# A change to a kernel

A Trainium2 kernel in Tile for eight cores. Each change is traced through the code before it is run; then its result is given, and at the end why.

## The inputs

From the reference program:

~~~python
kernel_name = 'mk_recurrent_d1_jaxref_r2_e43003'
_drawn_inputs = setup_float32
def setup_float32(seed: int=0):
    np.random.seed(seed)
    _w = jnp.asarray
    def _L0_attn_setup():
        import jax, jax.numpy as jnp
        import numpy as np
        B, C, L = (64, 256, 2048)
        key = jax.random.key(0)
        x = jax.random.normal(key, (B, C, L), dtype=jnp.float32)
        return {'x': x}
    _L0_attn_in = _L0_attn_setup()
    def _L0_ffn_setup():
        import jax, jax.numpy as jnp
        import numpy as np
        def sparsemax(z):
            E = z.shape[-1]
            z_sorted = -jnp.sort(-z, axis=-1)
            z_cum = jnp.cumsum(z_sorted, axis=-1)
            k = jnp.arange(1, E + 1, dtype=z.dtype)
            support = 1.0 + k * z_sorted > z_cum
            k_z = jnp.sum(support, axis=-1, keepdims=True)
            tau_sum = jnp.take_along_axis(z_cum, k_z.astype(jnp.int32) - 1, axis=-1)
            tau = (tau_sum - 1.0) / k_z.astype(z.dtype)
            return jnp.maximum(z - tau, 0.0)
        key = jax.random.key(0)
        ks = jax.random.split(key, 6)
        B, S, D_IN, D_OUT, E, R = (8, 1024, 2048, 2048, 8, 16)
        x = jax.random.normal(ks[0], (B, S, D_IN), dtype=jnp.float32)
        W_base = jax.random.normal(ks[1], (D_OUT, D_IN), dtype=jnp.float32) * D_IN ** (-0.5)
        b_base = jax.random.normal(ks[2], (D_OUT,), dtype=jnp.float32) * 0.01
        W_router = jax.random.normal(ks[3], (E, D_IN), dtype=jnp.float32) * D_IN ** (-0.5)
        b_router = jnp.zeros((E,), dtype=jnp.float32)
        lora_A = jax.random.normal(ks[4], (E, D_IN, R), dtype=jnp.float32) * D_IN ** (-0.5)
        lora_B = jnp.zeros((E, R, D_OUT), dtype=jnp.float32)
        return {'x': x, 'W_base': W_base, 'b_base': b_base, 'W_router': W_router, 'b_router': b_router, 'lora_A': lora_A, 'lora_B': lora_B}
    _L0_ffn_in = _L0_ffn_setup()
    _d = {'L0_attn_x': _L0_attn_in['x'], 'L0_ffn_W_base': _L0_ffn_in['W_base'], 'L0_ffn_b_base': _L0_ffn_in['b_base'], 'L0_ffn_W_router': _L0_ffn_in['W_router'], 'L0_ffn_b_router': _L0_ffn_in['b_router'], 'L0_ffn_lora_A': _L0_ffn_in['lora_A'], 'L0_ffn_lora_B': _L0_ffn_in['lora_B']}
    _x0 = _d['L0_attn_x']
    _d['L0_attn_x'] = jax.random.normal(jax.random.fold_in(jax.random.key(0), 1), (2, 2048, 2048), dtype=_x0.dtype)
    del _x0
    return _d
def setup_float32(seed=0):
    import zlib
    import numpy as np
    out = dict(_drawn_inputs(seed))
    spreads = {'L0_ffn_b_router': (0.0, 0.658), 'L0_ffn_lora_B': (0.0, 0.1)}
    factors = {'L0_ffn_b_base': 8.0}
    for name, (base, spread) in spreads.items():
        noise = np.random.default_rng([zlib.crc32(name.encode()), seed]).standard_normal(out[name].shape)
        drawn = base * np.exp(spread * noise) if base else spread * noise
        out[name] = jnp.asarray(drawn.astype(out[name].dtype))
    for name, factor in factors.items():
        out[name] = (out[name] * factor).astype(out[name].dtype)
    return out
def setup_inputs():
    return {k: jnp.asarray(v).astype(jnp.bfloat16) for k, v in setup_float32(0).items()}
~~~

## The kernel

This version passes the check below.

~~~python
from concourse import mybir, bass
from concourse.libnrt import PhysicalAddress, get_dma_mask_from_physical, logical_to_physical_core_id
BF = mybir.dt.bfloat16
F32 = mybir.dt.float32
I32 = mybir.dt.int32
ACT = mybir.ActivationFunctionType
ALU = mybir.AluOpType
AX = mybir.AxisListType
ET = mybir.EngineType
P = 128
D = 2048
KT = 16
NQ = 4
QW = 512
JW = 64
NT = 4
E = 8
R = 16
EPS = 1e-5
def input_shard_spec():
    return {"L0_attn_x": (None, ("core_a", "core_b", "hbm"), None)}
def kernel(tc, ins, outs):
    nc = tc.nc
    x_d = ins["L0_attn_x"]
    W_d = ins["L0_ffn_W_base"]
    b_d = ins["L0_ffn_b_base"]
    Wr_d = ins["L0_ffn_W_router"]
    br_d = ins["L0_ffn_b_router"]
    A_d = ins["L0_ffn_lora_A"]
    B_d = ins["L0_ffn_lora_B"]
    out = outs[0]
    out_v = out.rearrange("n (r ct p) (q c) -> n ct q p r c", r=8, ct=2, q=NQ)
    groups = [list(range(8))]
    class Pinned:
        def __init__(self, engine):
            self._engine = engine
        def __getattr__(self, name):
            call = getattr(self._engine, name)
            def issue(*args, **kwargs):
                return tc.keep_in_program_order(call(*args, **kwargs))
            return issue
    V, S, T, G, L = Pinned(nc.vector), Pinned(nc.scalar), Pinned(nc.tensor), Pinned(nc.gpsimd), Pinned(nc.sync)
    def last_on(engine):
        return next(i for i in reversed(nc.cur_bb.bb.instructions) if i.engine == engine)
    def gate(ins, dep):
        tc.add_manual_dep(
            ins.ins, dep.ins.name,
            mybir.DependencyInfo(mybir.DependencyClass.Sync, mybir.DependencyReason.DATA), reason="load order",
        )
    with (
        tc.sbuf_pool(name="const", bufs=1) as cp,
        tc.sbuf_pool(name="big", bufs=1) as big,
        tc.sbuf_pool(name="work", bufs=4) as wk,
        tc.sbuf_pool(name="small", bufs=1) as sm,
        tc.psum_pool(name="pt", bufs=2) as pt_pool,
        tc.psum_pool(name="ph", bufs=1) as ph_pool,
        tc.psum_pool(name="pg", bufs=1) as pg_pool,
        tc.psum_pool(name="pm", bufs=4) as pm_pool,
        tc.tile_pool(name="dram", bufs=1, space=bass.MemoryType.DRAM) as dp,
    ):
        idb = cp.tile([P, P], BF, name="idb")
        G.memset(idb[:], 1.0)
        G.affine_select(
            out=idb[:], in_=idb[:], pattern=[[-1, P]], base=0, channel_multiplier=1,
            compare_op=ALU.is_equal, fill=0.0,
        )
        idf = cp.tile([P, P], F32, name="idf")
        G.memset(idf[:], 1.0)
        G.affine_select(
            out=idf[:], in_=idf[:], pattern=[[-1, P]], base=0, channel_multiplier=1,
            compare_op=ALU.is_equal, fill=0.0,
        )
        nhalf = sm.tile([P, 1], F32, name="nhalf")
        G.memset(nhalf[:], -0.5)
        ones1 = sm.tile([P, 1], BF, name="ones1")
        V.memset(ones1[:], 1.0)
        smask = sm.tile([P, NT, E], F32, name="smask")
        V.memset(smask[:], 1.0)
        V.memset(smask[:, :, 0:1], 0.0)
        invk = sm.tile([P, NT, E], F32, name="invk")
        for e in range(E):
            V.memset(invk[:, :, e:e + 1], 1.0 / (e + 1))
        ones_r = sm.tile([1, P], BF, name="ones_r")
        V.memset(ones_r[:], 1.0)
        warm = sm.tile([P, 1], F32, name="warm")
        V.memset(warm[:], 0.0)
        epsq = sm.tile([P, 1], F32, name="epsq")
        V.memset(epsq[:], 0.25 * EPS)
        wz = sm.tile([P, QW], BF, name="wz")
        V.memset(wz[:], 0.0)
        pwarm = pg_pool.tile([P, QW], F32, name="pg")
        def spin(count):
            for _ in range(count):
                T.matmul(pwarm[:], wz[:, 0:P], wz[:], start=True, stop=True)
        sts = [sm.tile([P, 4, 6], F32, name=f"st{t}") for t in range(NT)]
        for t in (1, 2, 3):
            V.memset(sts[t][:, 3, 0:1], 512.0)
        ORDER = [0, 2, 1, 3]
        stage = big.tile([P, 2, D], BF, name="stage")
        land = big.tile([P, 3 * D], BF, name="land")
        w_nat = [stage[0:JW, 0, :], stage[0:JW, 1, :], land[0:JW, 2 * D:], land[JW:P, 2 * D:]]
        x_sb = [big.tile([P, D], BF, name=f"x{t}") for t in range(NT)]
        def load_x(q, t):
            n, ct = divmod(t, 2)
            return q.dma_start(out=x_sb[t][:], in_=x_d[n, ct * P:(ct + 1) * P, :])
        def load_w(eng, pid, q):
            return eng.dma_start(out=w_nat[q], in_=W_d[bass.ds(pid * JW + q * QW, JW), :])
        for h in range(2):
            L.dma_start(out=x_sb[0][:, h * 1024:(h + 1) * 1024], in_=x_d[0, 0:P, h * 1024:(h + 1) * 1024])
        apid = nc.scalar.partition_id()
        load_w(S, apid, 0)
        load_w(S, apid, 1)
        load_x(S, 2)
        S.activation(warm[:], warm[:], ACT.Abs_reciprocal_sqrt, bias=epsq[:], scale=0.25)
        pid = nc.sync.partition_id()
        a_nat = land[:, 0:D].rearrange("p (e k r) -> p e k r", e=E, k=KT)
        r_nat = sm.tile([P, E, KT], BF, name="r_nat")
        br_bc = sm.tile([P, E], BF, name="br_bc")
        wsend = [big.tile([P, KT, JW], BF, name=f"wsend{q}") for q in range(NQ)]
        wT = [big.tile([P, 8, KT, JW], BF, name=f"wT{q}") for q in range(NQ)]
        g_sb = sm.tile([P, 2 * KT], F32, name="g_sb")
        gall = sm.tile([P, 8, 2 * KT], F32, name="gall")
        NSB = 2
        rdr = [dp.tile([7, P, QW], BF, name=f"rdr{i}") for i in range(3)]
        rsb = [big.tile([P, 7, QW], BF, name=f"rsb{i}") for i in range(NSB)]
        xn = [big.tile([P, D], BF, name=f"xn{t}") for t in range(NT)]
        xT = big.tile([P, KT, NT * P], BF, name="xT")
        mvs = [sm.tile([P, 2], F32, name=f"mv{t}") for t in range(NT)]
        rst = [sm.tile([P, 1], F32, name=f"rst{t}") for t in range(NT)]
        sums = [sm.tile([P, 2], F32, name=f"sums{t}") for t in range(NT)]
        negm = [sm.tile([P, 1], F32, name=f"negm{t}") for t in range(NT)]
        def transposes(src):
            ps = [pt_pool.tile([P, 8, P], BF, name="pt") for half in range(2)]
            for half in range(2):
                for kk in range(8):
                    T.transpose(ps[half][:, kk, :], src[:, half * 8 + kk, :], idb[:])
            return ps
        def w_transpose(q, k0, k1, pool, name):
            ps = pool.tile([P, k1 - k0, JW], BF, name=name)
            src = w_nat[q].rearrange("p (d k) -> p k d", k=KT)
            for k in range(k0, k1):
                T.transpose(ps[:, k - k0, :], src[:, k, :], idb[0:JW, 0:JW])
            return ps
        def w_transpose23(half):
            src = land[:, 2 * D:].rearrange("p (d k) -> p k d", k=KT)
            ps = pt_pool.tile([P, 8, P], BF, name="pt")
            for kk in range(8):
                T.transpose(ps[:, kk, :], src[:, half * 8 + kk, :], idb[:])
            return ps
        def w_evac23(ps):
            for half in range(2):
                for q in (2, 3):
                    S.mul(wsend[q][:, half * 8:(half + 1) * 8, :], ps[half][:, :, (q - 2) * JW:(q - 1) * JW], 0.5)
        def w_evac(q, ps, base, cuts):
            for k0, k1 in zip(cuts, cuts[1:]):
                ev = S.mul(wsend[q][:, k0:k1, :], ps[:, k0 - base:k1 - base, :], 0.5)
            return ev
        def x_transpose(t):
            return transposes(xn[t][:].rearrange("p (d k) -> p k d", k=KT))
        def x_evac(t, ps, half, eng, k0=0, k1=8):
            dst = xT[:, half * 8 + k0:half * 8 + k1, t * P:(t + 1) * P]
            if eng is V:
                V.tensor_copy(out=dst, in_=ps[half][:, k0:k1, :])
            else:
                S.copy(out=dst, in_=ps[half][:, k0:k1, :])
        def bn(t, c):
            V.bn_stats(out=sts[t][:, c, :], in_=x_sb[t][:, c * 512:(c + 1) * 512])
        def bn_end(t, triples=8):
            V.bn_aggr(out=mvs[t][:], in_=sts[t][:].rearrange("p a b -> p (a b)")[:, 0:triples * 3])
            V.tensor_scalar(out=rst[t][:], in0=mvs[t][:, 1:2], scalar1=0.25, scalar2=0.25 * EPS, op0=ALU.mult, op1=ALU.add)
        def act_sum(t):
            S.activation(xn[t][:], x_sb[t][:], ACT.Copy, accum_out=sums[t][:, 0:1])
            S.mul(negm[t][:], sums[t][:, 0:1], -1.0 / D)
        def act_sq(t):
            S.activation(xn[t][:], x_sb[t][:], ACT.Square, bias=negm[t][:], accum_out=sums[t][:, 1:2])
        def act_end(t):
            V.tensor_scalar(out=mvs[t][:, 0:1], in0=negm[t][:], scalar1=-1.0, scalar2=None, op0=ALU.mult)
            V.tensor_scalar(out=rst[t][:], in0=sums[t][:, 1:2], scalar1=0.25 / D, scalar2=0.25 * EPS, op0=ALU.mult, op1=ALU.add)
        def rpow(t):
            G.tensor_tensor(out=rst[t][:], in0=rst[t][:], in1=nhalf[:], op=ALU.pow)
        def act_bn(t, c):
            cs = slice(c * 512, (c + 1) * 512)
            S.activation(xn[t][:, cs], x_sb[t][:, cs], ACT.Copy, scale=-1.0 / 512, accum_out=negm[t][:])
            S.activation(xn[t][:, cs], x_sb[t][:, cs], ACT.Square, bias=negm[t][:], accum_out=sts[t][:, c, 2:3])
            S.mul(sts[t][:, c, 1:2], negm[t][:], -1.0)
        def bn_end_act(t, triples=8):
            V.bn_aggr(out=mvs[t][:], in_=sts[t][:].rearrange("p a b -> p (a b)")[:, 0:triples * 3])
            S.activation(rst[t][:], mvs[t][:, 1:2], ACT.Abs_reciprocal_sqrt, bias=epsq[:], scale=0.25)
        def norm(t):
            for k in (slice(0, 8), slice(8, KT)):
                V.tensor_scalar(
                    out=xn[t][:].rearrange("p (d k) -> p d k", k=KT)[:, :, k], in0=x_sb[t][:].rearrange("p (d k) -> p d k", k=KT)[:, :, k],
                    scalar1=mvs[t][:, 0:1], scalar2=rst[t][:], op0=ALU.subtract, op1=ALU.mult,
                )
        h_sb = sm.tile([P, NT, E * R], F32, name="h_sb")
        z = sm.tile([P, NT, E], F32, name="z")
        zs = sm.tile([P, NT, E], F32, name="zs")
        zc = sm.tile([P, NT, E], F32, name="zc")
        tau = sm.tile([P, NT], F32, name="tau")
        wgt = sm.tile([P, NT, E], F32, name="wgt")
        hw = sm.tile([P, NT, E * R], BF, name="hw")
        hwT = cp.tile([P, NT, P], BF, name="hwT")
        acomb = cp.tile([P, KT, E * R + E], BF, name="acomb")
        def make_acomb():
            V.tensor_scalar(
                out=acomb[:, :, 0:E * R].rearrange("p k (e r) -> p k e r", e=E),
                in0=a_nat.rearrange("p e k r -> p k e r"), scalar1=0.5, scalar2=None, op0=ALU.mult,
            )
            V.tensor_scalar(
                out=acomb[:, :, E * R:], in0=r_nat[:].rearrange("p e k -> p k e"), scalar1=0.5, scalar2=None, op0=ALU.mult,
            )
        def lora_a(j):
            t = ORDER[j]
            ps = pg_pool.tile([P, E * R + E], F32, name="pg") if j == 1 else ph_pool.tile([P, E * R + E], F32, name="ph")
            for k in range(KT):
                T.matmul(ps[:], xT[:, k, t * P:(t + 1) * P], acomb[:, k, :], start=(k == 0), stop=(k == KT - 1))
            return ps
        def lora_evac(j, ps):
            V.tensor_copy(out=h_sb[:, j, :], in_=ps[:, 0:E * R])
            V.tensor_tensor(out=z[:, j, :], in0=ps[:, E * R:], in1=br_bc[:], op=ALU.add)
        def sparsemax(j0, j1):
            m = j1 - j0
            for j in range(j0, j1):
                V.max(out=zs[:, j, :], in_=z[:, j, :])
            sl = slice(j0, j1)
            V.tensor_tensor_scan(
                out=zc[:, sl].rearrange("p t e -> p (t e)"), data0=smask[:, sl].rearrange("p t e -> p (t e)"),
                data1=zs[:, sl].rearrange("p t e -> p (t e)"), initial=0.0, op0=ALU.mult, op1=ALU.add,
            )
            V.scalar_tensor_tensor(out=zc[:, sl], in0=zc[:, sl], scalar=-1.0, in1=invk[:, sl], op0=ALU.add, op1=ALU.mult)
            V.tensor_reduce(out=tau[:, sl], in_=zc[:, sl], axis=AX.X, op=ALU.max)
            V.tensor_tensor(out=wgt[:, sl], in0=z[:, sl], in1=tau[:, sl].unsqueeze(2).broadcast_to([P, m, E]), op=ALU.subtract)
            V.tensor_scalar(out=wgt[:, sl], in0=wgt[:, sl], scalar1=0.0, scalar2=None, op0=ALU.max)
            V.tensor_tensor(
                out=hw[:, sl].rearrange("p t (e r) -> p (t e) r", e=E),
                in0=h_sb[:, sl].rearrange("p t (e r) -> p (t e) r", e=E),
                in1=wgt[:, sl].rearrange("p t e -> p (t e)").unsqueeze(2).broadcast_to([P, m * E, R]),
                op=ALU.mult,
            )
        def hw_transpose(j0, j1):
            psh = pt_pool.tile([P, NT, P], BF, name="pt")
            for j in range(j0, j1):
                T.transpose(psh[:, j, :], hw[:, j, :], idb[:])
            V.tensor_copy(out=hwT[:, j0:j1], in_=psh[:, j0:j1, :])
        Dt = [big.tile([P, D], BF, name=f"D{ct}") for ct in range(2)]
        prods = {}
        def diff(ct):
            V.tensor_tensor(out=Dt[ct][:], in0=xn[2 + ct][:], in1=xn[ct][:], op=ALU.subtract)
        def prod(n, ct):
            prods[n, ct] = stage[:, n, :] if ct == 0 else land[:, n * D:(n + 1) * D]
            V.tensor_tensor(out=prods[n, ct], in0=xn[n * 2 + ct][:], in1=Dt[ct][:], op=ALU.mult)
        def main_w(ps, q, t, k0, k1, r0=0, r1=8, first=True):
            for k in range(k0, k1):
                T.matmul(
                    ps[:, r0 * JW:r1 * JW].rearrange("p (r j) -> p r j", r=r1 - r0), xT[:, k, t * P:(t + 1) * P],
                    wT[q][:, r0:r1, k, :], start=first and k == 0, stop=False,
                )
        def main_b(ps, q, t, r0=0, r1=8):
            T.matmul(
                ps[:, r0 * JW:r1 * JW], hwT[:, ORDER.index(t), :], B_sb[:, q * QW + r0 * JW:q * QW + r1 * JW],
                start=False, stop=True,
            )
        def pm():
            return pm_pool.tile([P, QW], F32, name="pm")
        def silu(ps, q, c0=0, c1=QW):
            f = wk.tile([P, QW], F32, name="f", bufs=3)
            V.tensor_tensor(out=f[:, c0:c1], in0=ps[:, c0:c1], in1=b_bc[:, q * QW + c0:q * QW + c1], op=ALU.add)
            g = wk.tile([P, QW], BF, name="g", bufs=5)
            S.activation(g[:, c0:c1], f[:, c0:c1], ACT.Silu)
            return g
        tsrc = [sm.tile([KT, 2], F32, name=f"tsrc{q}") for q in range(NQ)]
        tok = [sm.tile([KT, 8, 2], F32, name=f"tok{q}") for q in range(NQ)]
        qv = sm.tile([KT, 2, P], BF, name="qv")
        def q_bcast(q):
            qb = wk.tile([P, 2, QW], BF, name="qb", bufs=1)
            for n in range(2):
                ps = pt_pool.tile([P, QW], F32, name="pt")
                for kk in range(4):
                    T.matmul(ps[:, kk * P:(kk + 1) * P], idb[0:KT, q * 4 + kk:q * 4 + kk + 1].broadcast_to([KT, P]), qv[:, n, :], start=True, stop=True)
                S.copy(out=qb[:, n, :], in_=ps[:])
            return qb
        def make_s(q, t, qb):
            n, ct = divmod(t, 2)
            cs = slice(q * QW, (q + 1) * QW)
            pr = wk.tile([P, QW], BF, name="pr", bufs=2)
            V.tensor_tensor(out=pr[:], in0=qb[:, n, :], in1=Dt[ct][:, cs], op=ALU.mult)
            V.tensor_tensor(out=xn[t][:, cs], in0=xn[t][:, cs], in1=pr[:], op=ALU.add)
        def flat(q):
            return wT[q][:].rearrange("p r k j -> p (r k j)")
        def landing(i):
            q, j = divmod(i, NT)
            if q == 0:
                if j < 2:
                    return rsb[j], rsb[j][:]
                return rdr[j - 2], rdr[j - 2][:].rearrange("r p c -> p r c")
            half = j % 2
            if j < 2:
                return wT[q - 1], flat(q - 1)[:, half * 4096:half * 4096 + 7 * QW].rearrange("p (r c) -> p r c", r=7)
            if q == 3:
                return wT[0], flat(0)[:, half * 4096:half * 4096 + 7 * QW].rearrange("p (r c) -> p r c", r=7)
            if q == 2:
                return rsb[half], rsb[half][:]
            if half == 0:
                return land, land[:, 0:7 * QW].rearrange("p (r c) -> p r c", r=7)
            return rdr[2], rdr[2][:].rearrange("r p c -> p r c")
        sent = []
        def finish(cc, slots, q, t, g, c0=0, c1=QW, dest=None, local=None):
            n, ct = divmod(t, 2)
            part = c1 - c0 < QW
            o = wk.tile([P, QW // 2], BF, name="oh", bufs=6) if part else wk.tile([P, QW], BF, name="o", bufs=3)
            oc, cs = slice(c0, c1), slice(q * QW + c0, q * QW + c1)
            V.tensor_tensor(out=o[:], in0=g[:, oc], in1=xn[t][:, cs], op=ALU.mult)
            done = V.tensor_tensor(out=o[:], in0=o[:], in1=x_sb[t][:, cs], op=ALU.add)
            view = landing(q * NT + ORDER.index(t))[1][:, :, oc] if dest is None else dest
            cuts = {1: [1, 8], 2: [1, 7, 8], 3: [1, 3, 7, 8]}[len(slots)]
            parts = list(zip(cuts, cuts[1:], [cc.sems[i] for i in slots]))
            for arm in tc.SwitchCoreId([ET.Pool, ET.SP], n=128):
                r = arm.logical % 8
                root = PhysicalAddress.from_phys(logical_to_physical_core_id(arm.logical - r, arm.node_id_4))
                if r:
                    mask = get_dma_mask_from_physical(arm.pa.phys, root.phys)
                    low, c = 0, 0
                    for bit in range(16):
                        if mask >> bit & 1 and c < 8:
                            low |= 1 << bit
                            c += 1
                    cc.remote_dma(view[:, r - 1, :], o[:], remote_sem=next(s for lo, hi, s in parts if lo <= r < hi), pid=root.pnc, routing_id=root.rid, dma_engine_mask=low, local_sem=local)
                    if local is not None:
                        if o not in sent:
                            sent.append(o)
                        if len(slots) == 2:
                            cc.wait_inc(local, len(sent) * 8, acquire_for_writing=[b[:] for b in sent])
                else:
                    nc.sync.dma_start(out=out_v[n, ct, q, :, 0, oc], in_=o[:])
                    for lo, hi, arrived in parts:
                        cc.wait_inc(arrived, (hi - lo) * 8, acquire=[view[:, lo - 1:hi - 1, :]])
                        nc.sync.dma_start(out=out_v[n, ct, q, :, lo:hi, oc], in_=view[:, lo - 1:hi - 1, :])
            return done
        with tc.collective(
            replica_groups=groups,
            shared_outs=[b[:] for b in wT + rdr + rsb + tok + [gall, land]],
            sems=15,
        ) as cc:
            W0, W1, W23, G_SEM, CREDIT, TILE, LOCAL = (0, 2, 3, 4), 1, 14, 5, 6, 10, 13
            SLOT = [
                ((0,), (2,), (3,), (4,)), ((G_SEM,), (TILE,), (TILE + 1,), (TILE + 2,)),
                ((0,), (2,), (W1,), (CREDIT,)), ((G_SEM,),),
            ]
            SLOT_HALF = [(TILE,), (TILE + 1,), (3,), (4,), (CREDIT + 1, CREDIT + 2), (0, 2, TILE + 2)]
            def credit(q, release):
                for b in release:
                    V.memset(b, 0.0)
                V.memset(tsrc[q][:], 0.0)
                sem = cc.sems[CREDIT + q]
                with tc.issue_after(last_on(ET.Pool)):
                    inc = cc.remote_dma_broadcast_einops(tok[q][:], tsrc[q][:], remote_sem=sem, repeat="R p f -> S p R f")
                return sem, inc, tok[q]
            def take(c):
                cc.wait_inc(c[0], c[1], acquire=[c[2][:]], block_collective=True)
            owed = {}
            def gather(dst, src, sem, buf, wait=True):
                with tc.issue_after(last_on(ET.Pool)):
                    inc = cc.remote_dma_broadcast_einops(dst, src, remote_sem=sem, repeat="R p f -> S p R f")
                owed[sem] = owed.get(sem, 0) + inc
                if wait:
                    cc.wait_inc(sem, owed[sem], acquire=[buf])
            def gather_w(q, k0=0, k1=KT, sem=None, wait=False):
                dst = wT[q][:, :, k0:k1, :]
                gather(
                    dst.rearrange("p r k j -> p r (k j)"), wsend[q][:, k0:k1, :].rearrange("p k j -> p (k j)"),
                    cc.sems[sem], dst, wait,
                )
            spin(7)
            wa = w_transpose(0, 0, 4, pt_pool, "pt")
            wb = w_transpose(0, 4, KT, pt_pool, "pt")
            w_evac(0, wa, 0, (0, 4))
            for c in range(4):
                bn(0, c)
            bn_end_act(0)
            w_ev = w_evac(0, wb, 4, (4, 8, KT))
            for i in range(4):
                gather_w(0, i * 4, i * 4 + 4, W0[i], wait=True)
            b_bc = cp.tile([P, D], BF, name="b_bc")
            B_sb = cp.tile([P, D], BF, name="B_sb")
            gate(load_x(L, 1), w_ev)
            L.dma_start(out=a_nat, in_=A_d.rearrange("e (p k) r -> p e k r", p=P))
            L.dma_start(out=r_nat[:], in_=Wr_d.rearrange("e (p k) -> p e k", p=P))
            L.dma_start(out=br_bc[:], in_=br_d[:].unsqueeze(0).broadcast_to([P, E]))
            load_x(L, 3)
            L.dma_start(
                out=land[:, 2 * D:], in_=W_d.rearrange("(q c) d -> q c d", q=NQ)[2:4, bass.ds(pid * JW, JW), :],
            )
            L.dma_start(out=B_sb[:], in_=B_d.rearrange("e r o -> (e r) o"))
            L.dma_start(out=b_bc[:], in_=b_d[:].unsqueeze(0).broadcast_to([P, D]))
            w1 = w_transpose(1, 0, KT, ph_pool, "ph")
            spin(1)
            act_bn(2, 3)
            norm(0)
            x0 = x_transpose(0)
            spin(1)
            bn(2, 0)
            x_evac(0, x0, 0, V, 0, 4)
            x_evac(0, x0, 0, S, 4, 8)
            bn(2, 1)
            bn(2, 2)
            bn_end_act(2, 7)
            x_evac(0, x0, 1, S)
            norm(2)
            w_evac(1, w1, 0, (0, 8, KT))
            p00 = pm()
            main_w(p00, 0, 0, 0, 8)
            x2 = x_transpose(2)
            x_evac(2, x2, 0, V)
            x_evac(2, x2, 1, S)
            diff(0)
            prod(0, 0)
            main_w(p00, 0, 0, 8, KT)
            gather_w(1, 0, KT, W1, wait=True)
            act_bn(1, 3)
            for c in range(3):
                bn(1, c)
            bn_end_act(1, 7)
            S.activation(warm[:], warm[:], ACT.Silu)
            norm(1)
            make_acomb()
            p02 = pm()
            main_w(p02, 0, 2, 0, KT)
            act_bn(3, 3)
            bn(3, 0)
            x1 = x_transpose(1)
            x_evac(1, x1, 0, V)
            x_evac(1, x1, 1, S)
            l0 = lora_a(0)
            bn(3, 1)
            lora_evac(0, l0)
            bn(3, 2)
            bn_end(3, 7)
            rpow(3)
            prod(1, 0)
            wt0 = w_transpose23(0)
            lora_evac(1, lora_a(1))
            wt1 = w_transpose23(1)
            w_evac23([wt0, wt1])
            gather_w(2, 0, 12, W23)
            norm(3)
            diff(1)
            lora_evac(2, lora_a(2))
            p01 = pm()
            main_w(p01, 0, 1, 0, 4)
            x3 = x_transpose(3)
            x_evac(3, x3, 0, S)
            x_evac(3, x3, 1, S)
            prod(0, 1)
            V.tensor_tensor(out=prods[0, 0], in0=prods[0, 0], in1=prods[0, 1], op=ALU.add)
            prod(1, 1)
            V.tensor_tensor(out=prods[1, 0], in0=prods[1, 0], in1=prods[1, 1], op=ALU.add)
            sparsemax(0, 3)
            psg = pg_pool.tile([P, 2, KT], F32, name="pg")
            def gram(n):
                for k in range(KT):
                    T.matmul(psg[:, n, k:k + 1], prods[n, 0][:, k * P:(k + 1) * P], ones1[:], start=True, stop=True)
            main_w(p01, 0, 1, 4, KT)
            gram(0)
            l3 = lora_a(3)
            p03 = pm()
            main_w(p03, 0, 3, 0, 2)
            gram(1)
            S.copy(out=g_sb[:], in_=psg[:].rearrange("p n k -> p (n k)"))
            gather(gall[:], g_sb[:], cc.sems[G_SEM], gall[:])
            gather_w(2, 12, KT, W23)
            gather_w(3, 0, KT, W23)
            cc.wait_inc(cc.sems[W23], owed[cc.sems[W23]], acquire=[wT[2][:], wT[3][:]])
            lora_evac(3, l3)
            main_w(p03, 0, 3, 2, 7)
            hw_transpose(0, 3)
            main_w(p03, 0, 3, 7, 9)
            gs = sm.tile([P, 2 * KT], F32, name="gs")
            V.tensor_reduce(out=gs[:], in_=gall[:].rearrange("p r f -> p f r"), axis=AX.X, op=ALU.add)
            main_b(p00, 0, 0)
            main_b(p02, 0, 2)
            psgt = pg_pool.tile([KT, 2, P], F32, name="pg")
            for n in range(2):
                T.transpose(psgt[:, n, :], gs[:, n * KT:(n + 1) * KT], idf[:])
            gt = sm.tile([KT, 2 * P], F32, name="gt")
            S.activation(gt[:], psgt[:].rearrange("k n f -> k (n f)"), ACT.Tanh, scale=0.125 / (D ** 0.5))
            sparsemax(3, 4)
            for n in range(2):
                V.tensor_scalar(
                    out=qv[:, n, :], in0=gt[:, n * P:(n + 1) * P], scalar1=0.25, scalar2=0.25 if n == 0 else -0.25,
                    op0=ALU.mult, op1=ALU.add,
                )
            q_dr = dp.tile([2, D], BF, name="q_dr")
            L.dma_start(out=q_dr[:].rearrange("n (k f) -> k n f", k=KT), in_=qv[:])
            L.dma_start(out=stage[:, 0:2, QW:], in_=q_dr[:, QW:].unsqueeze(0).broadcast_to([P, 2, D - QW]))
            main_b(p01, 0, 1)
            main_w(p03, 0, 3, 9, 12)
            hw_transpose(3, 4)
            qb = q_bcast(0)
            g00 = silu(p00, 0)
            main_w(p03, 0, 3, 12, KT)
            main_b(p03, 0, 3)
            g02 = silu(p02, 0)
            def put(j, t, g):
                make_s(0, t, qb)
                finish(cc, SLOT[0][j], 0, t, g)
            put(0, 0, g00)
            g01 = silu(p01, 0)
            put(1, 2, g02)
            g03 = silu(p03, 0)
            c = credit(0, [])
            put(2, 1, g01)
            put(3, 3, g03)
            for q in range(1, NQ):
                qb = stage[:, 0:2, q * QW:(q + 1) * QW]
                take(c)
                for j, t in enumerate(ORDER):
                    ps = pm()
                    if (q, j) == (NQ - 1, NT - 2):
                        take(c)
                    if q == NQ - 1 and j >= NT - 3:
                        for half in range(2):
                            i = (j - NT + 3) * 2 + half
                            c0, c1 = half * QW // 2, (half + 1) * QW // 2
                            if half:
                                ps = pm()
                            if i == 5:
                                T.matmul(ps[:, c0:c1], ones_r[:], b_bc[0:1, q * QW + c0:q * QW + c1], start=True, stop=False)
                            main_w(ps, q, t, 0, KT, half * 4, half * 4 + 4, first=i < 5)
                            main_b(ps, q, t, half * 4, half * 4 + 4)
                            if half == 0:
                                make_s(q, t, qb)
                            if i == 5:
                                g = wk.tile([P, QW], BF, name="g", bufs=5)
                                S.activation(g[:, c0:c1], ps[:, c0:c1], ACT.Silu)
                            else:
                                g = silu(ps, q, c0, c1)
                            flat_at = (flat(2)[:, 4096:], flat(2)[:, 6144:], flat(0), flat(0)[:, 4096:], land, flat(1))[i]
                            finish(
                                cc, SLOT_HALF[i], q, t, g, c0, c1,
                                flat_at[:, 0:7 * QW // 2].rearrange("p (r c) -> p r c", r=7), cc.sems[LOCAL] if i < 5 else None,
                            )
                        continue
                    main_w(ps, q, t, 0, KT)
                    main_b(ps, q, t)
                    make_s(q, t, qb)
                    g = silu(ps, q)
                    if j == NT - 1:
                        c = credit(q, {0: [], 1: [r[0:1, 0, 0:2] for r in rsb], 2: [wT[0][0:1, 0, 0, 0:2], wT[0][0:1, 4, 0, 0:2], land[0:1, 0:2]]}[q])
                    finish(cc, SLOT[q][j], q, t, g)
                    if (q, j) == (NQ - 1, 0):
                        c = credit(q, [wT[0][0:1, 0, 0, 0:2], wT[0][0:1, 4, 0, 0:2], land[0:1, 0:2], wT[1][0:1, 0, 0, 0:2], wT[1][0:1, 4, 0, 0:2]])
~~~

## The check

Each version is built for the chip and then run in the instruction-level simulator with its race detector on. The run must end, and the outputs must be finite and agree with the reference within bounds. A version can fail by a data race, a semaphore race, a deadlock, NaN or inf, wrong values, a read of memory that it has not written, or a refusal by the build. The simulator fills memory that was never written with NaN and refuses most reads of bytes that still belong to an earlier tile. Tile gives a tile its slot at its first write; tiles of one tag take their slots in the order in which the code first writes them, while other ready work may be reordered; a deadlock over slots is found when the kernel is built.

## Change 1, to the kernel above

~~~diff
--- before.py
+++ after.py
@@ -290,9 +290,9 @@
         def landing(i):
             q, j = divmod(i, NT)
             if q == 0:
-                if j < 2:
-                    return rsb[j], rsb[j][:]
-                return rdr[j - 2], rdr[j - 2][:].rearrange("r p c -> p r c")
+                if j >= 2:
+                    return rsb[j - 2], rsb[j - 2][:]
+                return rdr[j], rdr[j][:].rearrange("r p c -> p r c")
             half = j % 2
             if j < 2:
                 return wT[q - 1], flat(q - 1)[:, half * 4096:half * 4096 + 7 * QW].rearrange("p (r c) -> p r c", r=7)
@@ -339,19 +339,19 @@
         with tc.collective(
             replica_groups=groups,
             shared_outs=[b[:] for b in wT + rdr + rsb + tok + [gall, land]],
-            sems=15,
+            sems=13,
         ) as cc:
-            W0, W1, W23, G_SEM, CREDIT, TILE, LOCAL = (0, 2, 3, 4), 1, 14, 5, 6, 10, 13
+            W0, W1, W23, G_SEM, CREDIT, TILE, LOCAL = (0, 2, 3, 4), 1, 12, 5, (6, 7, 1, 12), 8, 11
             SLOT = [
                 ((0,), (2,), (3,), (4,)), ((G_SEM,), (TILE,), (TILE + 1,), (TILE + 2,)),
-                ((0,), (2,), (W1,), (CREDIT,)), ((G_SEM,),),
+                ((0,), (2,), (3,), (4,)), ((CREDIT[0],),),
             ]
-            SLOT_HALF = [(TILE,), (TILE + 1,), (3,), (4,), (CREDIT + 1, CREDIT + 2), (0, 2, TILE + 2)]
+            SLOT_HALF = [(G_SEM,), (TILE,), (TILE + 1,), (TILE + 2,), (0, 2), (CREDIT[1], W1, 3)]
             def credit(q, release):
                 for b in release:
                     V.memset(b, 0.0)
                 V.memset(tsrc[q][:], 0.0)
-                sem = cc.sems[CREDIT + q]
+                sem = cc.sems[CREDIT[q]]
                 with tc.issue_after(last_on(ET.Pool)):
                     inc = cc.remote_dma_broadcast_einops(tok[q][:], tsrc[q][:], remote_sem=sem, repeat="R p f -> S p R f")
                 return sem, inc, tok[q]
@@ -548,4 +548,4 @@
                         c = credit(q, {0: [], 1: [r[0:1, 0, 0:2] for r in rsb], 2: [wT[0][0:1, 0, 0, 0:2], wT[0][0:1, 4, 0, 0:2], land[0:1, 0:2]]}[q])
                     finish(cc, SLOT[q][j], q, t, g)
                     if (q, j) == (NQ - 1, 0):
-                        c = credit(q, [wT[0][0:1, 0, 0, 0:2], wT[0][0:1, 4, 0, 0:2], land[0:1, 0:2], wT[1][0:1, 0, 0, 0:2], wT[1][0:1, 4, 0, 0:2]])
+                        c = credit(q, [wT[0][0:1, 0, 0, 0:2], wT[0][0:1, 4, 0, 0:2], land[0:1, 0:2], wT[1][0:1, 0, 0, 0:2], wT[1][0:1, 4, 0, 0:2], rsb[0][0:1, 0, 0:2]])
~~~

### Trace

1. Hunks in order.
 - `landing`, q = 0: j = 0, 1 now land in rdr[0], rdr[1] (DRAM), and j = 2, 3 in rsb[0], rsb[1].
 - `sems=15` becomes 13. W23 moves 14→12, the CREDIT range 6..9 becomes the tuple (6, 7, 1, 12), TILE 10→8, LOCAL 13→11.
 - SLOT row 2 becomes 0, 2, 3, 4, and row 3 becomes (6). SLOT_HALF becomes (5), (8), (9), (10), (0, 2), (7, 1, 3).
 - `credit` indexes `CREDIT[q]`.
 - The credit of q = 3 gains the release `rsb[0][0:1, 0, 0:2]`.

2. Indices. The used set is W0 = 0, 2, 3, 4, W1 = 1, G = 5, credits 6, 7, 1, 12, TILE..TILE+2 = 8, 9, 10, LOCAL = 11 and W23 = 12. The largest is 12, inside 13. Every use of CREDIT in the printed code is now subscripted: `CREDIT[0]`, `CREDIT[1]`, `CREDIT[q]`. `for lo, hi, s in parts` gets tuples of length 1, 2 and 3 as before: i = 4 has two and i = 5 has three, so `len(slots) == 2` still selects i = 4 for the LOCAL wait. LOCAL 11 has no other user.

3. Shapes of the swapped landings. rsb[i] is [P, 7, QW]; rdr[i] rearranged is p r c of the same extents. `view[:, r - 1, :]` and the root's output DMA take either. rdr[0] and rdr[1] have no other user, and rsb is used again only at q = 2, j = 2, 3. The root reads each one only after `cc.wait_inc(arrived, (hi - lo) * 8, acquire=[...])`, so no unwritten bytes are read.

4. Every semaphore reuse is now checked for the earlier wait preceding the later increment. Counts are relative: semaphore 5 already served a gather and then tiles with 7·8 = 56 in the old code. The question per semaphore is whether the receiver's earlier wait is ordered before the later sender's DMA. Ordering comes from the credits: the root's V memsets a landing buffer after its output DMA has read it, then `V.memset(tsrc[q][:], 0.0)`, then the broadcast; a sender passes `take(c)` with `block_collective=True` before its next tiles.

5. Semaphores 3 and 4 at q = 2. The old map kept them out of q = 2, because credit(1) released only rsb, which then held q0 j = 0, 1. Can q2 j = 2 now meet the wait of q0 j = 2? credit(1) releases `[r[0:1, 0, 0:2] for r in rsb]`, and rsb[0], rsb[1] now hold q0 j = 2 (semaphore 3) and j = 3 (semaphore 4). Each memset follows the output DMA that follows that wait. The landing swap is what closes it.

6. That swap removes the direct release for semaphores 0 and 2 (q0 j = 0, 1 in rdr). Can q2 j = 0 on semaphore 0 come early? On the root the waits and the `nc.sync.dma_start` calls of finish are written j = 0, 1, 2, 3. The output DMA of rsb[1] is issued on SP after the j = 3 wait, behind the j = 0 and j = 1 waits in SP's stream. What matters is that the waits were passed, not that the rdr output DMAs completed, since rdr[0] and rdr[1] are not written again. Issue order is therefore enough here. The engine that carries `wait_inc` is not printed; the DMAs that follow it are on SP, and each j's DMA cannot go before its wait.

7. Data at q = 2. j = 0, 1 land in wT[1]: credit(1) is placed after silu of q1 j = 3 in V's order, and that add reads the PSUM of the last q1 matmul, so wT[1] is read out. j = 2, 3 land in rsb, released by the two memsets of credit(1). Those memsets now wait for the root's q0 j = 3 output. Could that cycle? The senders issue q0 j = 3 in put(3, 3, g03), before `take` of credit(0), needing nothing from credit(1). No cycle.

8. Semaphore 1, trips: W1 gather, credit(2), then i = 5 for r = 3..6. A core sends credit(2) only after taking credit(1) from all; a peer's credit(1) follows its q = 1 matmuls on wT[1], which the W1 wait acquired. The i = 5 sends come after the take at `(q, j) == (NQ - 1, NT - 2)`; the root's credit(3) is issued after its own take of credit(2) at the start of q = 3. Ordered both times.

9. Semaphore 12: W23, then credit(3). A credit(3) is sent after the take of credit(2), which every peer sends after its q = 2 matmuls, hence after the W23 wait that acquired wT[2] and wT[3].

10. Semaphores 6 and 7. credit(0) on 6 is taken at q = 1; q3 j = 0 reuses it after credit(2), which the root sends later than that take. credit(1) on 7 is taken at q = 2; i = 5 reuses it for r = 1, 2 after credit(3).

11. Last quarter, middle trips.
 - i = 0 on 5 and i = 1 on 8 run after credit(2) only. Their former users are q1 j = 0 and 1, landed in wT[0] halves at 0 and 4096. credit(2) memsets `wT[0][0:1, 0, 0, 0:2]` and `wT[0][0:1, 4, 0, 0:2]`; r = 4 starts at 4·1024 = 4096. Both are covered.
 - i = 2 on 9 follows q1 j = 2 (land), released by credit(2), and lies past credit(3) anyway.
 - i = 3 on 10 follows q1 j = 3 (rdr[2]). credit(3) memsets wT[1], whose reads on SP come after the q1 j = 3 wait.
 - i = 4 on 0 and 2 follows q2 j = 0, 1, landed in the wT[1] halves, both released by credit(3).

12. i = 5, r = 7 on semaphore 3: the earlier wait is q2 j = 2, landing in rsb[0]. Releasing wT[1] alone proves only j = 0 and 1. Is j = 2 proved? The added `rsb[0][0:1, 0, 0:2]` makes V wait for the q2 j = 2 output, so semaphore 3 has been consumed.

13. The new memset itself: V on bf16 in SBUF, partition 0, two elements; legal. No remote write to rsb[0] comes after q2 j = 2, and that one is ordered by the acquire. It delays credit(3) until all q2 j = 2 tiles arrive, which senders issue before credit(2), so no wait closes on itself.

14. Last-quarter destinations are unchanged: wT[2] from 4096 and 6144 (1792 wide each), wT[0] at 0 and 4096, land, wT[1]. q3 j = 0 occupies wT[2] 0..3583, disjoint from these. The releases for them are retained.

15. Weighing: each reused index has an earlier wait ordered by a credit. The riskiest new access is the q2 j = 0 increment on semaphore 0, closed through rsb[1]'s release and the SP order of the waits; next is semaphore 3 at i = 5, closed by the added rsb[0] memset. The residual risk is how the unprinted `wait_inc` is placed. The forecast is a pass.

Verdict before the run: it passes the check (chance of passing: 83 in 100).

### Result

The version passed the check.

## Why change 1 passed

A near version deadlocked:

~~~text
concourse.bass_interp.DeadlockException: Deadlock detected!
 Core 6 deadlocked waiting for Sem124 (DMAHOSTGEN1_88), sem=72 is_ge 80 in instruction I-25976
 Core 6 deadlocked waiting for Sem102 (collective_1_88), sem=32 is_ge 48 in instruction I-15602
~~~

From that version to this one:

~~~diff
--- before.py
+++ after.py
@@ -355,6 +355,5 @@
                 with tc.issue_after(last_on(ET.Pool)):
                     inc = cc.remote_dma_broadcast_einops(tok[q][:], tsrc[q][:], remote_sem=sem, repeat="R p f -> S p R f")
-                owed[sem] = owed.get(sem, 0) + inc
-                return sem, owed[sem], tok[q]
+                return sem, inc, tok[q]
             def take(c):
                 cc.wait_inc(c[0], c[1], acquire=[c[2][:]], block_collective=True)
~~~

It holds because every semaphore that change 1 reuses has its earlier wait ordered before the later senders. The easiest place to break was the q = 2 tiles on semaphores 3 and 4. credit(1) memsets both `rsb` buffers, which the swapped `landing` now fills from q0 j = 2 and 3, the earlier users of those semaphores. For i = 5 on semaphore 3, the added `rsb[0][0:1, 0, 0:2]` does the same after q2 j = 2. This order is read from the code: no version with the new semaphore map but without the swap or without that memset is shown.

The near version shows the counting rule. `CREDIT` now puts credit(2) on semaphore 1, which also carries the W1 gather. `cc.wait_inc` announces a further gain, so `return sem, inc, tok[q]` is right. Returning `owed[sem]` counted the gather again. With 16 per push, 16 + 16 = 32 arrive, while 16 + 32 = 48 are announced, which is the message's `sem=32 is_ge 48` on `collective_1_88`. Credit(3) on 12 would show 112. The W23 wait on 12 is itself for 3·16 = 48, but it stands before the first announcement in which the two versions differ, that of credit(2), and the version that passed gets through it. So semaphore 1 is the match: the message names no line, and `cc.sems[1]` follows from these counts. The take uses `block_collective=True`, so this core's later sends stop. The Sem124 line, 72 of 80, is likely a consequence.

The rule comes from the tools' settled facts and the message. Before change 1 each credit had an unshared semaphore up to its take, so both forms would announce 16 there (not run).

On a chip. No chip run of this version is shown, and a pass in the simulator leaves that open.

The trace in hindsight. Steps 5 and 12 decided it: the `rsb` memsets order reused semaphores 3 and 4. Step 15 is wrong to call the q2 j = 0 increment on semaphore 0 a new access: the old `SLOT` row 2 already had `(0,)` there, and only its ordering, now through rsb[1] and the SP order, is new. Recounted: 7·8 = 56, 4·1024 = 4096, widths 7·256 = 1792 and 7·512 = 3584, indices up to 12 of 13.

Step 4's "Counts are relative" was stated without a line; the near version's 48 against 32 supports it. Steps 8 and 9 checked the order on semaphores 1 and 12 but not the announced amounts, the point on which the near version fails. Steps 6 and 15 left open which engine carries `wait_inc`: by default none does, and the output DMAs that read the acquired view wait. The pass settles that doubt for the simulator only.

To carry over. When a change puts a credit on a semaphore that an earlier gather used, check both that the earlier wait is ordered before the new increments and that `wait_inc` is given only the new gain, not a running total already announced.
